# A change to a kernel

A Trainium2 kernel in Tile for eight cores. Each change is traced through the code before it is run; then its result is given, and at the end why.

## The inputs

From the reference program:

~~~python
kernel_name = 'mk_hybrid_d1_jaxref_r8_ff9226'
~~~

The reference program's inputs, by name, type and shape, before any split over the cores:

~~~text
L0_attn_a_x: bfloat16 [1, 1024, 256]
L0_attn_a_norm_w: bfloat16 [256]
L0_attn_a_wq: bfloat16 [2048, 256]
L0_attn_a_wk: bfloat16 [2048, 256]
L0_attn_a_wv: bfloat16 [2048, 256]
L0_attn_a_wo: bfloat16 [256, 2048]
L0_attn_a_qA: bfloat16 [16, 256]
L0_attn_a_qB: bfloat16 [2048, 16]
L0_attn_a_kA: bfloat16 [16, 256]
L0_attn_a_kB: bfloat16 [2048, 16]
L0_attn_a_vA: bfloat16 [16, 256]
L0_attn_a_vB: bfloat16 [2048, 16]
L0_attn_a_oA: bfloat16 [16, 2048]
L0_attn_a_oB: bfloat16 [256, 16]
L0_attn_b_Wq: bfloat16 [256, 2048]
L0_attn_b_Wk: bfloat16 [256, 512]
L0_attn_b_Wv: bfloat16 [256, 512]
L0_attn_b_Wo: bfloat16 [2048, 256]
L0_ffn_gate_w: bfloat16 [16, 256]
L0_ffn_w_gate: bfloat16 [16, 176, 256]
L0_ffn_w_up: bfloat16 [16, 176, 256]
L0_ffn_w_down: bfloat16 [16, 256, 176]
L0_ffn_sw_gate: bfloat16 [352, 256]
L0_ffn_sw_up: bfloat16 [352, 256]
L0_ffn_sw_down: bfloat16 [256, 352]
~~~

## The kernel

This version passes the check below.

~~~python
import numpy as np
import ml_dtypes
import concourse.bass as bass
from concourse import mybir
from concourse.masks import make_identity
BF = mybir.dt.bfloat16
F32 = mybir.dt.float32
I32 = mybir.dt.int32
AF = mybir.ActivationFunctionType
ALU = mybir.AluOpType
AX = mybir.AxisListType
CORES = ("core_a", "core_b", "hbm")
NEG = -1.0e30
NORM_A = 64.0
NORM_B = 512.0
ALL = [list(range(8))]
def input_shard_spec():
    rows = (CORES, None)
    cols = (None, CORES)
    return {
        "L0_attn_a_x": (None, CORES, None),
        "L0_attn_a_wq": rows, "L0_attn_a_wk": rows, "L0_attn_a_wv": rows,
        "L0_attn_a_qB": rows, "L0_attn_a_kB": rows, "L0_attn_a_vB": rows,
        "L0_attn_a_wo": cols, "L0_attn_a_oA": cols,
        "L0_attn_b_Wq": cols, "L0_attn_b_Wk": cols, "L0_attn_b_Wv": cols,
        "L0_ffn_w_gate": (CORES, None, None),
        "L0_ffn_w_up": (CORES, None, None),
        "L0_ffn_w_down": (CORES, None, None),
    }
def _rope(n, half):
    theta = 1.0 / 10000.0 ** (np.arange(half, dtype=np.float32) / half)
    f = np.arange(n, dtype=np.float32)[None, :] * theta[:, None]
    return np.cos(f), np.sin(f)
def _tables():
    bf = ml_dtypes.bfloat16
    c, s = _rope(1024, 64)
    rope_a = np.concatenate([c, c, s, -s], 0).reshape(2, 128, 1024).transpose(1, 0, 2).reshape(128, 2048)
    c, s = _rope(1024, 32)
    cos_b = np.concatenate([c, c, c, c], 0)
    sin_b = np.concatenate([-s, s, -s, s], 0)
    q = np.arange(128)[:, None]
    j = np.arange(192)[None, :]
    m_a = np.where((j >= q + 1) & (j <= q + 64), 0.0, NEG)
    k = np.arange(128)[:, None]
    qq = np.arange(128)[None, :]
    cur = np.where((k <= qq) & (k >= qq - 63), 0.0, NEG)
    prev = np.where(k >= qq[:, :64] + 65, 0.0, NEG)
    mt_a = np.concatenate([cur, prev], 1)
    m_b = np.where(qq <= k, 0.0, NEG)
    mt_b = np.where(k <= qq, 0.0, NEG)
    misc = np.concatenate([m_a, m_a, mt_a, mt_a, m_b, mt_b, mt_b], 1)
    return rope_a.astype(bf), np.concatenate([cos_b, sin_b], 1).astype(bf), misc.astype(bf)
def kernel(tc, ins, outs):
    nc = tc.nc
    pid = nc.sync.partition_id()
    g_ = {k.replace("L0_", ""): v for k, v in ins.items()}
    rope_a_np, rope_b_np, misc_np = _tables()
    rope_a_d = nc.inline_tensor(rope_a_np, name="rope_a_tab")
    rope_b_d = nc.inline_tensor(rope_b_np, name="rope_b_tab")
    misc_d = nc.inline_tensor(misc_np, name="misc_tab")
    order = {mybir.EngineType.PE, mybir.EngineType.Activation, mybir.EngineType.DVE}
    with tc.sbuf_pool(name="const", bufs=1) as cp, tc.sbuf_pool(name="work", bufs=2) as wp, tc.manual_schedule(engines=order):
        early = tc.sbuf_pool(name="early", bufs=1)
        ep = early.__enter__()
        warm = cp.tile([128, 2], F32, name="warm")
        nc.vector.memset(warm[:], 0.0)
        nc.scalar.activation(warm[0:1, 0:1], warm[0:1, 1:2], AF.Exp)
        A3 = ep.tile([128, 4, 256], BF, name="A3")
        nc.vector.memset(A3[:], 0.0)
        BT = ep.tile([128, 4, 2, 128], BF, name="BT")
        nc.vector.memset(BT[:], 0.0)
        ld = nc.sync.dma_start
        x_own = cp.tile([128, 256], BF, name="x_own")
        ld(out=x_own[:], in_=g_["attn_a_x"][0, :, :])
        w3 = cp.tile([128, 3, 2, 256], BF, name="w3")
        B3 = ep.tile([128, 4, 2, 16], BF, name="B3")
        nw = cp.tile([128, 2], BF, name="nw")
        rope_a = ep.tile([128, 2, 1024], BF, name="rope_a")
        rope_src = rope_a_d[:, :].rearrange("p (a n) -> p a n", a=2)
        for i, n in ((1, "k"), (0, "q"), (2, "v")):
            ld(out=B3[:, i, :, :], in_=g_[f"attn_a_{n}B"][:, :].rearrange("(c p) r -> p c r", p=128))
            ld(out=w3[:, i, :, :], in_=g_[f"attn_a_w{n}"][:, :].rearrange("(c p) d -> p c d", p=128))
            ld(out=A3[0:16, i, :], in_=g_[f"attn_a_{n}A"][:, :])
            if i == 1:
                ld(out=nw[:], in_=g_["attn_a_norm_w"][:].rearrange("(c p) -> p c", p=128))
            if i == 0:
                ld(out=rope_a[:, :, 0:512], in_=rope_src[:, :, 0:512])
        wo_n = cp.tile([128, 2, 256], BF, name="wo_n")
        ld(out=B3[:, 3, :, :], in_=g_["attn_a_oB"][:, :].rearrange("(c p) r -> p c r", p=128))
        ld(out=A3[0:16, 3, :], in_=g_["attn_a_oA"][:, :])
        ld(out=wo_n[:], in_=g_["attn_a_wo"][:, :].rearrange("(c p) f -> p c f", p=128))
        gn = {}
        grem = {}
        def load_gu(n):
            t = ep.tile([128, 3, 256], BF, name=f"n_{n}")
            src = g_[f"ffn_w_{n}"][:, :, :].rearrange("e i h -> (e i) h")
            ld(out=t[:, 0:2, :], in_=src[0:256, :].rearrange("(c p) h -> p c h", p=128))
            ld(out=t[0:96, 2, :], in_=src[256:352, :])
            ld(out=t[96:128, 2, :], in_=g_[f"ffn_sw_{n}"][bass.ds(pid * 32, 32), :])
            gn[n] = t
        misc = cp.tile([128, 1152], BF, name="misc")
        mask_a = misc[:, 0:384]
        maskT_a = misc[:, 384:768]
        mask_b = misc[:, 768:896]
        load_gu("gate")
        ld(out=rope_a[:, :, 512:1024], in_=rope_src[:, :, 512:1024])
        load_gu("up")
        ld(out=maskT_a, in_=misc_d[:, 384:768])
        dn = ep.tile([128, 2, 384], BF, name="dn")
        for e in range(2):
            ld(out=dn[:, :, e * 176:(e + 1) * 176], in_=g_["ffn_w_down"][e, :, :].rearrange("(c p) i -> p c i", p=128))
        ld(out=dn[:, :, 352:384], in_=g_["ffn_sw_down"][:, bass.ds(pid * 32, 32)].rearrange("(c p) i -> p c i", p=128))
        for n in ("gate", "up"):
            r = cp.tile([96, 256], BF, name=f"r_{n}")
            ld(out=r[:], in_=g_[f"ffn_sw_{n}"][256:352, :])
            grem[n] = r
        drem = cp.tile([128, 2, 96], BF, name="drem")
        ld(out=drem[:], in_=g_["ffn_sw_down"][:, 256:352].rearrange("(c p) i -> p c i", p=128))
        gw_n = cp.tile([16, 256], BF, name="gw_n")
        ld(out=gw_n[:], in_=g_["ffn_gate_w"][:, :])
        ld(out=mask_a, in_=misc_d[:, 0:384])
        ld(out=mask_b, in_=misc_d[:, 768:896])
        wqb = cp.tile([128, 2, 4, 64], BF, name="wqb")
        ld(out=wqb[:], in_=g_["attn_b_Wq"][:, :].rearrange("(c p) (h j) -> p c h j", p=128, h=4))
        wkb = cp.tile([128, 2, 64], BF, name="wkb")
        ld(out=wkb[:], in_=g_["attn_b_Wk"][:, :].rearrange("(c p) j -> p c j", p=128))
        wvb = cp.tile([128, 2, 64], BF, name="wvb")
        ld(out=wvb[:], in_=g_["attn_b_Wv"][:, :].rearrange("(c p) j -> p c j", p=128))
        rope_b = cp.tile([128, 2, 1024], BF, name="rope_b")
        wob = cp.tile([128, 16, 256], BF, name="wob")
        mhalf = cp.tile([128, 2], F32, name="mhalf")
        nc.gpsimd.memset(mhalf[:], -0.5)
        ident = cp.tile([128, 128], BF, name="ident")
        make_identity(nc, ident[:])
        ones = cp.tile([128, 128], BF, name="ones")
        nc.gpsimd.memset(ones[:], 1.0)
        def stats(x):
            st = wp.tile([128, 6], F32, tag="st", name="st")
            nc.vector.bn_stats(st[:], x)
            mv = wp.tile([128, 2], F32, tag="mv", name="mv")
            nc.vector.bn_aggr(mv[:], st[:])
            return mv
        def rstd(mv):
            ve = wp.tile([128, 1], F32, tag="ve", name="ve")
            nc.vector.tensor_scalar(ve[:], mv[:, 1:2], 1e-5, None, op0=ALU.add)
            r = wp.tile([128, 1], F32, tag="r", name="r")
            nc.gpsimd.tensor_tensor(r[:], ve[:], mhalf[:, 0:1], op=ALU.pow)
            return r
        def gather(dst, src, pat, kind, **kw):
            with tc.collective(replica_groups=ALL, shared_outs=[dst[:]], sems=1, **kw) as cc:
                inc = cc.remote_dma_broadcast_einops(dst[:], src[:], remote_sem=cc.sems[0], **{kind: pat})
                cc.wait_inc(cc.sems[0], inc, acquire=[dst[:]])
        def heat(pp, tag, n, bufs):
            p = pp.tile([128, 512], F32, tag=tag, name="heat", bufs=bufs)
            for _ in range(n):
                nc.tensor.matmul(p[:], ident[:], w3[:, 1, :, :], start=True, stop=True)
        def last_pool():
            return next(i for i in reversed(nc.cur_bb.bb.instructions) if i.engine == mybir.EngineType.Pool)
        woT = cp.tile([128, 8, 2, 256], BF, name="woT")
        GT = cp.tile([128, 8, 2, 384], BF, name="GT")
        UT = cp.tile([128, 8, 2, 384], BF, name="UT")
        DT = cp.tile([128, 8, 3, 256], BF, name="DT")
        gwT = cp.tile([128, 2, 16], F32, name="gwT")
        dremT = cp.tile([96, 256], BF, name="dremT")
        rT = {n: cp.tile([128, 2, 96], BF, name=f"rT_{n}") for n in ("gate", "up")}
        osend = cp.tile([128, 8, 2, 128], BF, name="osend")
        orecv = cp.tile([128, 8, 2, 128], BF, name="orecv")
        xres = cp.tile([128, 256], F32, name="xres")
        with tc.psum_pool(name="p1", bufs=1) as pp:
            def ps(shape, tag, dt=F32, bufs=1):
                return pp.tile(shape, dt, tag=tag, name=tag, bufs=bufs)
            def b_transposed(i, tag, bufs=1):
                pb = ps([16, 2, 128], tag, BF, bufs)
                for c in range(2):
                    nc.tensor.transpose(pb[:, c, :], B3[:, i, c, :], ident[:])
                nc.scalar.activation(BT[0:16, i, :, :], pb[:], AF.Copy, scale=1.0 / 16)
            def fold(dst, w_nat, i, scale, tag):
                p = ps([128, 2, 256], tag, bufs=2)
                for oc in range(2):
                    for rc in range(2):
                        o = p[:, oc, rc * 128:(rc + 1) * 128]
                        nc.tensor.matmul(o, w_nat[:, rc, oc * 128:(oc + 1) * 128], ident[:], start=True, stop=False)
                        nc.tensor.matmul(o, A3[:, i, oc * 128:(oc + 1) * 128], BT[:, i, rc, :], start=False, stop=True)
                for oc in range(2):
                    if scale is None:
                        nc.scalar.copy(dst[:, oc, :], p[:, oc, :])
                    elif oc == 0:
                        nc.scalar.activation(dst[:, oc, :], p[:, oc, :], AF.Copy, scale=scale[:, oc:oc + 1])
                    else:
                        nc.vector.tensor_scalar(dst[:, oc, :], p[:, oc, :], scale[:, oc:oc + 1], None, op0=ALU.mult)
            b_transposed(1, "w")
            b_transposed(0, "o", 2)
            mv = stats(x_own[:])
            vv = wp.tile([128, 2], F32, tag="vv", name="vv")
            nc.vector.tensor_scalar(vv[:, 0:1], mv[:, 1:2], 1.0 + 1e-6, 1e-11, op0=ALU.mult, op1=ALU.add)
            nc.vector.tensor_scalar(vv[:, 1:2], mv[:, 1:2], 1e-5, None, op0=ALU.add)
            rs = wp.tile([128, 2], F32, tag="rs", name="rs")
            nc.gpsimd.tensor_tensor(rs[:], vv[:], mhalf[:], op=ALU.pow)
            h_own = wp.tile([128, 256], BF, tag="h_own", name="h_own")
            nc.vector.tensor_scalar(h_own[:], x_own[:], mv[:, 0:1], rs[:, 0:1], op0=ALU.subtract, op1=ALU.mult)
            pt = ps([128, 2, 128], "pt", BF)
            for c in range(2):
                nc.tensor.transpose(pt[:, c, :], h_own[:, c * 128:(c + 1) * 128], ident[:])
            hT_own = cp.tile([128, 2, 128], BF, name="hT_own")
            nc.vector.tensor_copy(hT_own[:], pt[:])
            hT = cp.tile([128, 8, 2, 128], BF, name="hT")
            gather(hT, hT_own, "R p c f -> S p R c f", "repeat")
            one_c = cp.tile([128, 1], F32, name="one_c")
            nc.gpsimd.memset(one_c[:], 1.0)
            va = ep.tile([128, 8, 2, 130], BF, name="va")
            nc.gpsimd.memset(va[:, :, :, 128:129], 1.0)
            vb = cp.tile([128, 8, 66], BF, name="vb")
            nc.gpsimd.memset(vb[:, :, 64:65], 1.0)
            ident2 = cp.tile([128, 192], BF, name="ident2")
            nc.gpsimd.tensor_copy(ident2[:, 0:128], ident[:])
            nc.gpsimd.tensor_copy(ident2[:, 128:192], ident[:, 0:64])
            ident_f = cp.tile([128, 128], F32, name="ident_f")
            nc.gpsimd.tensor_copy(ident_f[:], ident[:])
            nwf = cp.tile([128, 2, 2], F32, name="nwf")
            nc.scalar.activation(nwf[:, 0, :], nw[:], AF.Copy, scale=128.0 ** -0.25)
            nc.scalar.copy(nwf[:, 1, :], nw[:])
            wT = ep.tile([128, 3, 2, 256], BF, name="wT")
            fold(wT[:, 1, :, :], w3[:, 1, :, :], 1, nwf[:, 0, :], "pj")
            fold(wT[:, 0, :, :], w3[:, 0, :, :], 0, nwf[:, 0, :], "pj")
            woT_own = cp.tile([128, 2, 256], BF, name="woT_own")
            heat(pp, "st", 4, 2)
            KT = ep.tile([128, 2, 1024], BF, name="KT")
            QT = ep.tile([128, 2, 1024], BF, name="QT")
            raws = {}
            sqs = {}
            pool_last = []
            pT_bufs = [ep.tile([128, 2, 256], BF, name=f"pT{i}") for i in range(3)]
            for one in pT_bufs:
                nc.gpsimd.memset(one[:, :, 192:256], 0.0)
            def proj(i, h, g):
                p = ps([128, 512], "pj", bufs=2)
                for dc in range(2):
                    nc.tensor.matmul(p[:], wT[:, i, dc, h * 128:(h + 1) * 128], hT[:, 4 * g:4 * g + 4, dc, :], start=(dc == 0), stop=(dc == 1))
                raw = ep.tile([128, 512], BF, tag="raw", name="raw", bufs=8)
                nc.scalar.copy(raw[:], p[:])
                raws[i, h, g] = raw
                if g or h:
                    t1 = wp.tile([128, 512], BF, tag="t1", name="t1", bufs=6)
                    pool_last.append(nc.gpsimd.tensor_tensor(t1[:], raw[:], rope_a[:, 0, g * 512:(g + 1) * 512], op=ALU.mult))
                    t1s[i, h, g] = t1
            t1s = {}
            t2s = {}
            def rot_m(i, h, g):
                raw, ts = raws[i, h, g], slice(g * 512, (g + 1) * 512)
                t2 = t2s[i, h, g] = wp.tile([128, 512], BF, tag="t2", name="t2", bufs=4)
                if (i, h, g) not in t1s:
                    t1s[i, h, g] = wp.tile([128, 512], BF, tag="t1", name="t1", bufs=6)
                    nc.vector.tensor_tensor(t1s[i, h, g][:], raw[:], rope_a[:, 0, ts], op=ALU.mult)
                nc.vector.tensor_tensor(t2[0:64, :], raw[64:128, :], rope_a[64:128, 1, ts], op=ALU.mult)
                nc.vector.tensor_tensor(t2[64:128, :], raw[0:64, :], rope_a[0:64, 1, ts], op=ALU.mult)
            def rot_a(i, h, g):
                nc.vector.tensor_tensor((QT, KT)[i][:, h, g * 512:(g + 1) * 512], t1s[i, h, g][:], t2s[i, h, g][:], op=ALU.add)
            def square(i, h, g, eng):
                sq = ep.tile([128, 512], BF, tag="sq", name="sq", bufs=8)
                raw = raws[i, h, g]
                if eng is nc.scalar:
                    nc.scalar.activation(sq[:], raw[:], AF.Square)
                else:
                    eng.tensor_tensor(sq[:], raw[:], raw[:], op=ALU.mult)
                sqs[i, h, g] = sq
            def v_proj(t):
                p = ps([128, 256], "pj", bufs=2)
                for dc in range(2):
                    nc.tensor.matmul(p[:], hT[:, t, dc, :], wT[:, 2, dc, :], start=(dc == 0), stop=(dc == 1))
                nc.scalar.copy(va[:, t, :, 0:128], p[:].rearrange("p (h d) -> p h d", h=2))
            wsh = {}
            def prep_gu(n, c):
                if c == 0:
                    wsh[n] = cp.tile([128, 2, 384], BF, name=f"sh_{n}")
                p = ps([128, 3, 128], "w", BF)
                for b in range(3):
                    nc.tensor.transpose(p[:, b, :], gn[n][:, b, c * 128:(c + 1) * 128], ident[:])
                nc.scalar.copy(wsh[n][:, c, :], p[:].rearrange("p a b -> p (a b)"))
            dsh = cp.tile([128, 3, 256], BF, name="dsh")
            def prep_d(b):
                p = ps([128, 2, 128], "w", BF)
                for c in range(2):
                    nc.tensor.transpose(p[:, c, :], dn[:, c, b * 128:(b + 1) * 128], ident[:])
                nc.scalar.copy(dsh[:, b, :], p[:].rearrange("p a b -> p (a b)"))
            def prep_r(n):
                p = ps([128, 2, 96], "w", BF)
                for c in range(2):
                    nc.tensor.transpose(p[:, c, :], grem[n][:, c * 128:(c + 1) * 128], ident[0:96, 0:96])
                nc.vector.tensor_copy(rT[n][:], p[:])
            def prep_misc():
                p = ps([96, 256], "w", BF)
                for c in range(2):
                    nc.tensor.transpose(p[:, c * 128:(c + 1) * 128], drem[:, c, :], ident[:])
                nc.vector.tensor_copy(dremT[:], p[:])
                p = ps([128, 2, 16], "st", BF, 2)
                for c in range(2):
                    nc.tensor.transpose(p[:, c, :], gw_n[:, c * 128:(c + 1) * 128], ident[0:16, 0:16])
                nc.vector.tensor_copy(gwT[:], p[:])
            live = {}
            def score_mms(st, t, last):
                q = slice(t * 128, (t + 1) * 128)
                nc.tensor.matmul(st[:].rearrange("p a b -> p (a b)"), ident[:], maskT_a, start=True, stop=False, skip_group_check=True)
                for h in range(2):
                    nc.tensor.matmul(st[:, h, 0:128], KT[:, h, q], QT[:, h, q], start=False, stop=last, skip_group_check=True)
                    if t:
                        nc.tensor.matmul(st[:, h, 128:192], KT[:, h, (t - 1) * 128:t * 128], QT[:, h, t * 128:t * 128 + 64], start=False, stop=last, skip_group_check=True)
            def st_s(t):
                st = ps([128, 2, 192], "st", bufs=2)
                score_mms(st, t, True)
                pT = pT_bufs[t % 3]
                nc.scalar.activation(pT[:, :, 0:192], st[:], AF.Exp)
                live[t] = pT
            def st_c(t):
                pT = live[t]
                o = ps([128, 2, 130], "o", bufs=2)
                for h in range(2):
                    nc.tensor.matmul(o[:, h, 0:129], pT[:, h, 0:128], va[:, t, h, 0:129], start=True, stop=(t == 0))
                    if t:
                        nc.tensor.matmul(o[:, h, 0:129], pT[:, h, 128:256], va[:, t - 1, h, 0:129], start=False, stop=True)
                rc = wp.tile([128, 2], F32, tag="rc", name="rc")
                nc.vector.reciprocal(rc[:], o[:, :, 128])
                live[t] = (o, rc)
            def st_n(t):
                o, rc = live[t]
                on = wp.tile([128, 2, 128], BF, tag="on", name="on", bufs=3)
                nc.vector.tensor_tensor(on[:], o[:, :, 0:128], rc[:].unsqueeze(2).to_broadcast([128, 2, 128]), op=ALU.mult)
                live[t] = on
            def st_d(t):
                on = live[t]
                pt = ps([128, 2, 128], "pt", BF)
                for h in range(2):
                    nc.tensor.transpose(pt[:, h, :], on[:, h, :], ident[:])
                nc.scalar.copy(osend[:, t, :, :], pt[:])
            wq2 = cp.tile([128, 2, 4, 128], BF, name="wq2")
            wk2 = cp.tile([128, 2, 128], BF, name="wk2")
            def norms():
                nmp = ps([128, 8, 4], "st", bufs=2)
                for g in range(2):
                    for i, h in HEADS:
                        for t in range(4):
                            nc.tensor.matmul(nmp[:, 4 * g + t, 2 * i + h:2 * i + h + 1], sqs[i, h, g][:, t * 128:(t + 1) * 128], ones[:, 0:1], start=True, stop=True, skip_group_check=True)
                nmax = wp.tile([128, 1], F32, tag="nmax", name="nmax")
                nc.vector.reduce_max(nmax[:], nmp[:].rearrange("p a b -> p (a b)"), axis=AX.X)
                viol = wp.tile([128, 1], BF, tag="viol", name="viol")
                nc.vector.tensor_scalar(viol[:], nmax[:], NORM_A, None, op0=ALU.is_gt)
                return viol
            HEADS = ((1, 0), (0, 0), (1, 1), (0, 1))
            K0, Q0, K1, Q1 = HEADS
            def spread(items, stream):
                with tc.collective(replica_groups=ALL, shared_outs=[d[:] for d, _ in items], sems=len(items), stream=stream) as cc:
                    for k, (dst, src) in enumerate(items):
                        inc = cc.remote_dma_broadcast_einops(dst[:], src[:], remote_sem=cc.sems[k], repeat="R p c f -> S p R c f")
                        cc.wait_inc(cc.sems[k], inc, acquire=[dst[:]])
            proj(*K0, 0)
            proj(*Q0, 0)
            rot_m(*K0, 0)
            proj(*K1, 0)
            prep_gu("gate", 0)
            proj(*Q1, 0)
            prep_gu("gate", 1)
            rot_m(*Q0, 0)
            rot_a(*K0, 0)
            b_transposed(2, "o", 2)
            b_transposed(3, "o", 2)
            proj(*K0, 1)
            rot_m(*K1, 0)
            rot_a(*Q0, 0)
            fold(woT_own, wo_n, 3, None, "st")
            proj(*Q0, 1)
            rot_m(*Q1, 0)
            rot_a(*K1, 0)
            proj(*K1, 1)
            prep_gu("up", 0)
            fold(wT[:, 2, :, :], w3[:, 2, :, :], 2, nwf[:, 1, :], "st")
            proj(*Q1, 1)
            prep_gu("up", 1)
            rot_m(*K0, 1)
            rot_a(*Q1, 0)
            v_proj(0)
            v_proj(1)
            spread([(GT, wsh["gate"]), (woT, woT_own), (UT, wsh["up"])], "w")
            sent = last_pool()
            st_s(0)
            v_proj(2)
            rot_m(*Q0, 1)
            rot_a(*K0, 1)
            v_proj(3)
            st_s(1)
            st_c(0)
            v_proj(4)
            rot_m(*K1, 1)
            rot_a(*Q0, 1)
            st_n(0)
            v_proj(5)
            with tc.issue_after(pool_last[-1].ins), tc.issue_after(sent):
                for i, h, g in (K0 + (0,), Q0 + (0,), K0 + (1,), Q0 + (1,), K1 + (1,), Q1 + (1,)):
                    square(i, h, g, nc.gpsimd)
                xhat = wp.tile([128, 256], F32, tag="xhat", name="xhat")
                nc.gpsimd.tensor_scalar(xhat[:], x_own[:], mv[:, 0:1], rs[:, 1:2], op0=ALU.subtract, op1=ALU.mult)
                nc.gpsimd.tensor_tensor(xres[:], xhat[:], x_own[:], op=ALU.add)
            st_s(2)
            st_c(1)
            rot_m(*Q1, 1)
            rot_a(*K1, 1)
            st_n(1)
            st_d(0)
            v_proj(6)
            v_proj(7)
            st_s(3)
            st_c(2)
            rot_a(*Q1, 1)
            st_n(2)
            st_d(1)
            st_c(3)
            st_n(3)
            for i, h in HEADS[2:]:
                square(i, h, 0, nc.vector)
            st_s(4)
            st_d(2)
            st_s(5)
            st_d(3)
            prep_r("gate")
            st_c(4)
            prep_r("up")
            st_s(6)
            st_n(4)
            st_c(5)
            prep_d(0)
            st_s(7)
            st_d(4)
            st_n(5)
            st_c(6)
            prep_d(1)
            st_d(5)
            st_n(6)
            st_c(7)
            viol = norms()
            st_n(7)
            st_d(6)
            prep_d(2)
            heat(pp, "pj", 1, 2)
            pv = ps([1, 1], "st", bufs=2)
            nc.tensor.matmul(pv[:], viol[:], ones[:, 0:1], start=True, stop=True)
            flag = wp.tile([1, 1], I32, tag="flag", name="flag")
            nc.vector.tensor_copy(flag[:], pv[:])
            st_d(7)
            prep_misc()
            heat(pp, "pj", 5, 2)
            fv = nc.values_load(flag[0:1, 0:1], min_val=0, max_val=128)
            def with_max(t, q, k, v, dst):
                lo = 0 if t else 64
                s = ps([128, 2, 192], "st", bufs=2)
                for h in range(2):
                    nc.tensor.matmul(s[:, h, lo:192], ident[:], mask_a[:, h * 192 + lo:(h + 1) * 192], start=True, stop=False)
                    nc.tensor.matmul(s[:, h, lo:192], q[:, h, :], k[:, h, 64 + lo:256], start=False, stop=True)
                nm = wp.tile([128, 2], F32, tag="nm", name="nm")
                nc.vector.tensor_reduce(nm[:], s[:, :, lo:192], axis=AX.X, op=ALU.max, negate=True)
                dg = wp.tile([128, 2, 192], BF, tag="dg", name="dg")
                for h in range(2):
                    nc.vector.tensor_scalar(dg[:, h, :], ident2[:], nm[:, h:h + 1], None, op0=ALU.mult)
                n = 192 if t else 128
                st = ps([128, 2, 192], "st", bufs=2)
                nc.tensor.matmul(st[:].rearrange("p a b -> p (a b)"), ident[:], maskT_a, start=True, stop=False, skip_group_check=True)
                for h in range(2):
                    nc.tensor.matmul(st[:, h, 0:128], k[:, h, 128:256], q[:, h, :], start=False, stop=False, skip_group_check=True)
                    if t:
                        nc.tensor.matmul(st[:, h, 128:192], k[:, h, 0:128], q[:, h, 0:64], start=False, stop=False, skip_group_check=True)
                nc.tensor.matmul(st[:].rearrange("p a b -> p (a b)"), ones[:], dg[:].rearrange("p a b -> p (a b)"), start=False, stop=True, skip_group_check=True)
                pT = pT_bufs[0]
                nc.scalar.activation(pT[:, :, 0:n], st[:, :, 0:n], AF.Exp)
                o = ps([128, 2, 130], "o", bufs=2)
                for h in range(2):
                    nc.tensor.matmul(o[:, h, 0:129], pT[:, h, 0:128], v[:, 1, h, 0:129], start=True, stop=(t == 0))
                    if t:
                        nc.tensor.matmul(o[:, h, 0:129], pT[:, h, 128:256], v[:, 0, h, 0:129], start=False, stop=True)
                rc = wp.tile([128, 2], F32, tag="rc", name="rc")
                nc.vector.reciprocal(rc[:], o[:, :, 128])
                live["f"] = (o, rc)
                st_n("f")
                pt = ps([128, 2, 128], "pt", BF)
                for h in range(2):
                    nc.tensor.transpose(pt[:, h, :], live["f"][:, h, :], ident[:])
                nc.scalar.copy(dst, pt[:])
            with tc.If(fv > 0):
                def window(first, last, q0, v0):
                    q = ep.tile([128, 2, 128], BF, name="fq")
                    k = ep.tile([128, 2, 256], BF, name="fk")
                    v = ep.tile([128, 2, 2, 130], BF, name="fv")
                    nc.vector.tensor_copy(q[:], q0)
                    nc.vector.tensor_copy(k[:, :, 256 - last:256], first)
                    nc.vector.tensor_copy(v[:, 2 - last // 128:2, :, 0:129], v0)
                    return q, k, v
                with_max(0, *window(KT[:, :, 0:128], 128, QT[:, :, 0:128], va[:, 0:1, :, 0:129]), osend[:, 0, :, :])
                with tc.For_i(1, 8, 1) as i:
                    q, k, v = window(KT[:, :, bass.ds(i * 128 - 128, 256)], 256, QT[:, :, bass.ds(i * 128, 128)], va[:, bass.ds(i - 1, 2), :, 0:129])
                    with_max(1, q, k, v, osend[:, bass.ds(i, 1), :, :].rearrange("p a c f -> p (a c) f"))
        early.__exit__(None, None, None)
        late = tc.sbuf_pool(name="late", bufs=1)
        lp = late.__enter__()
        def open_y(pp, base):
            y = pp.tile([128, 256], F32, tag="y", name="y")
            nc.tensor.matmul(y[:], ident_f[:], base[:], start=True, stop=False)
            return y
        def out_proj(y, o_all, w_all):
            for r in range(16):
                nc.tensor.matmul(y[:], o_all[:, r // 2, r % 2, :], w_all(r), start=False, stop=(r == 15))
        def ffn(pp, y, after_stats=None):
            heat(pp, "g", 5, 2)
            mv = stats(y[:])
            xc = wp.tile([128, 256], F32, tag="fxc", name="fxc")
            nc.vector.tensor_scalar(xc[:], y[:], mv[:, 0:1], None, op0=ALU.subtract)
            r = rstd(mv)
            if after_stats is not None:
                after_stats(xc)
            pt = pp.tile([128, 2, 128], F32, tag="hT", name="xT", bufs=2)
            for c in range(2):
                nc.tensor.transpose(pt[:, c, :], xc[:, c * 128:(c + 1) * 128], ident_f[:])
            xb = wp.tile([128, 2, 128], BF, tag="fxb", name="fxb")
            nc.scalar.copy(xb[:], pt[:])
            xf = wp.tile([128, 2, 128], F32, tag="fxf", name="fxf")
            nc.vector.tensor_copy(xf[:], pt[:])
            live = {}
            def gate(k):
                n = 96 if k == 0 else 384
                g = pp.tile([128, 512], F32, tag="g", name="g", bufs=2)
                for dc in range(2):
                    nc.tensor.matmul(g[:, 0:n], xb[:, dc, :], rT["gate"][:, dc, :] if k == 0 else GT[:, k - 1, dc, :], start=(dc == 0), stop=(dc == 1))
                live["g", k] = g
            def up(k):
                n = 96 if k == 0 else 384
                u = pp.tile([128, 512], F32, tag="u", name="u", bufs=3)
                for dc in range(2):
                    nc.tensor.matmul(u[:, 0:n], xb[:, dc, :], rT["up"][:, dc, :] if k == 0 else UT[:, k - 1, dc, :], start=(dc == 0), stop=(dc == 1))
                live["u", k] = u
            def silu(k):
                n = 96 if k == 0 else 384
                sg = wp.tile([128, 384], BF, tag="sg", name="sg", bufs=6)
                nc.scalar.activation(sg[:, 0:n], live["g", k][:, 0:n], AF.Silu, scale=r[:])
                live["s", k] = sg
            def hold_u(k):
                us = wp.tile([128, 384], BF, tag="us", name="us", bufs=3)
                nc.scalar.copy(us[:], live["u", k][:, 0:384])
                live["u", k] = us
            def mul_t(k):
                u, sg = live["u", k], live["s", k]
                h = wp.tile([128, 384], BF, tag="h", name="h", bufs=3)
                if k == 0:
                    nc.vector.scalar_tensor_tensor(h[:, 0:96], sg[:, 0:96], r[:], u[:, 0:96], op0=ALU.mult, op1=ALU.mult)
                else:
                    R = k - 1
                    for (a, b, sc) in ((0, 176, cw[:, 2 * R:2 * R + 1]), (176, 352, cw[:, 2 * R + 1:2 * R + 2]), (352, 384, r[:])):
                        nc.vector.scalar_tensor_tensor(h[:, a:b], sg[:, a:b], sc, u[:, a:b], op0=ALU.mult, op1=ALU.mult)
                nb, m = (1, 96) if k == 0 else (3, 128)
                p = pp.tile([128, 3, 128], BF, tag="hT", name="hT", bufs=2)
                for b in range(nb):
                    nc.tensor.transpose(p[0:m, b, :], h[:, b * 128:b * 128 + m], ident[:])
                ht = wp.tile([128, 3, 128], BF, tag="ht", name="ht", bufs=3)
                nc.scalar.copy(ht[0:m, 0:nb, :], p[0:m, 0:nb, :])
                live["h", k] = ht
            def down(k):
                ht = live["h", k]
                if k == 0:
                    nc.tensor.matmul(y[:], ht[0:96, 0, :], dremT[:], start=False, stop=True, skip_group_check=True)
                else:
                    for b in range(3):
                        nc.tensor.matmul(y[:], ht[:, b, :], DT[:, k - 1, b, :], start=False, stop=False, skip_group_check=True)
            seq = [1, 2, 3, 4, 5, 6, 7, 8, 0]
            gate(1)
            lg = pp.tile([128, 16], F32, tag="hT", name="lg", bufs=2)
            for c in range(2):
                nc.tensor.matmul(lg[:], xf[:, c, :], gwT[:, c, :], start=(c == 0), stop=(c == 1))
            up(1)
            gate(2)
            up(2)
            rh = wp.tile([128, 2], F32, tag="rh", name="rh")
            nc.vector.tensor_scalar(rh[:, 0:1], r[:], 0.5, None, op0=ALU.mult)
            m8 = wp.tile([128, 8], F32, tag="m8", name="m8")
            nc.vector.max(m8[:], lg[:])
            nmx = wp.tile([128, 1], F32, tag="nmx", name="nmx")
            nc.vector.tensor_scalar(nmx[:], m8[:, 0:1], rh[:, 0:1], -1.0, op0=ALU.mult, op1=ALU.mult)
            silu(1)
            hold_u(1)
            th = wp.tile([128, 16], F32, tag="th", name="th")
            nc.scalar.activation(th[:], lg[:], AF.Tanh, bias=nmx[:], scale=rh[:, 0:1])
            silu(2)
            hold_u(2)
            gate(3)
            silu(3)
            up(3)
            hold_u(3)
            for k in (4, 5):
                gate(k)
                silu(k)
                up(k)
            nc.vector.memset(m8[:, 4:8], 3.0e38)
            rep = wp.tile([128, 16], F32, tag="rep", name="rep")
            nc.vector.match_replace(rep[:], m8[:], lg[:], -3.0e38)
            sel = wp.tile([128, 16], F32, tag="sel", name="sel")
            nc.vector.tensor_tensor(sel[:], rep[:], lg[:], op=ALU.not_equal)
            den = wp.tile([128, 16], F32, tag="den", name="den")
            nc.vector.tensor_scalar(den[:], th[:], -1.0, 1.0, op0=ALU.mult, op1=ALU.add)
            es = wp.tile([128, 16], F32, tag="es", name="es")
            nc.vector.scalar_tensor_tensor(es[:], th[:], 1.0, sel[:], op0=ALU.add, op1=ALU.mult)
            nc.vector.reciprocal(den[:], den[:])
            sume = wp.tile([128, 1], F32, tag="sume", name="sume")
            nc.vector.scalar_tensor_tensor(es[:], es[:], 1.0, den[:], op0=ALU.mult, op1=ALU.mult, accum_out=sume[:])
            rsum = wp.tile([128, 1], F32, tag="rsum", name="rsum")
            nc.vector.reciprocal(rsum[:], sume[:])
            cw = wp.tile([128, 16], F32, tag="cw", name="cw")
            nc.vector.tensor_scalar(cw[:], es[:], rsum[:], r[:], op0=ALU.mult, op1=ALU.mult)
            mul_t(1)
            mul_t(2)
            down(1)
            for step in range(5, 12):
                if step < 9:
                    gate(seq[step])
                    silu(seq[step])
                    up(seq[step])
                if step - 3 < 9:
                    mul_t(seq[step - 3])
                if step - 4 < 9:
                    down(seq[step - 4])
            down(seq[8])
            return live["h", 0]
        with tc.psum_pool(name="p2", bufs=1) as pp:
            y = open_y(pp, xres)
            gather(orecv, osend, "R p S c f -> S p R c f", "rearrange")
            nc.scalar.activation(warm[0:1, 0:1], osend[0:1, 7, 1, 0:1], AF.Silu)
            with tc.issue_after(last_pool()):
                spread([(DT, dsh)], "d")
                nc.gpsimd.tensor_copy(wk2[:, :, 0:64], wkb[:])
                nc.gpsimd.tensor_copy(wk2[:, :, 64:96], wkb[:, :, 32:64])
                nc.gpsimd.tensor_copy(wk2[:, :, 96:128], wkb[:, :, 0:32])
                nc.gpsimd.tensor_copy(wq2[:, :, :, 0:64], wqb[:])
                nc.gpsimd.tensor_copy(wq2[:, :, :, 64:96], wqb[:, :, :, 32:64])
                nc.gpsimd.tensor_copy(wq2[:, :, :, 96:128], wqb[:, :, :, 0:32])
            out_proj(y, orecv, lambda r: woT[:, r // 2, r % 2, :])
            def fetch_b(x):
                nc.vector.tensor_copy(rope_b[0:1, 0, 0:1], x[0:1, 0:1])
                nc.vector.tensor_copy(wob[0:1, 0, 0:1], x[0:1, 0:1])
            last = ffn(pp, y, fetch_b)
            ld(out=rope_b[:], in_=rope_b_d[:, :].rearrange("p (a n) -> p a n", a=2))
            ld(out=wob[:], in_=g_["attn_b_Wo"][:, :].rearrange("(c p) d -> p c d", p=128))
            rope_k = lp.tile([128, 1024], BF, name="rope_k")
            nc.gpsimd.tensor_copy(rope_k[0:64, :], rope_b[0:64, 0, :])
            nc.gpsimd.tensor_copy(rope_k[64:128, :], rope_b[64:128, 1, :])
            nc.scalar.activation(warm[0:1, 1:2], last[0:1, 0, 0:1], AF.Exp)
            heat(pp, "g", 6, 2)
            mv = stats(y[:])
            r = rstd(mv)
            xn = wp.tile([128, 256], BF, tag="bxn", name="bxn")
            nc.vector.tensor_scalar(xn[:], y[:], mv[:, 0:1], r[:], op0=ALU.subtract, op1=ALU.mult)
            pt = pp.tile([128, 2, 128], BF, tag="hT", name="bxT", bufs=2)
            for c in range(2):
                nc.tensor.transpose(pt[:, c, :], xn[:, c * 128:(c + 1) * 128], ident[:])
            bT_own = cp.tile([128, 2, 128], BF, name="bT_own")
            nc.vector.tensor_copy(bT_own[:], pt[:])
            x2 = cp.tile([128, 256], F32, name="x2")
            nc.vector.tensor_copy(x2[:], y[:])
            bT = hT
            gather(bT, bT_own, "R p c f -> S p R c f", "repeat")
            heat(pp, "g", 8, 2)
        Kb = lp.tile([128, 1024], BF, name="Kb")
        Qs = lp.tile([128, 8, 4, 128], BF, name="Qs")
        sq_k = lp.tile([128, 1024], BF, name="sq_k")
        sq_q = lp.tile([128, 8, 4, 128], BF, name="sq_q")
        osend2, orecv2 = osend, orecv
        ORDER = [7, 6, 0, 5, 1, 4, 2, 3]
        with tc.psum_pool(name="p3", bufs=1) as pp:
            def k_mm(t0, nt):
                n = nt * 128
                p = pp.tile([128, 512], F32, tag="pj", name="pj", bufs=2)
                for dc in range(2):
                    nc.tensor.matmul(p[:, 0:n], wk2[:, dc, :], bT[:, t0:t0 + nt, dc, :], start=(dc == 0), stop=(dc == 1))
                return p
            def k_mul(t0, nt, p):
                n = nt * 128
                tt = wp.tile([128, 512], BF, tag="t2", name="tk", bufs=4)
                nc.vector.tensor_tensor(tt[:, 0:n], p[:, 0:n], rope_k[:, t0 * 128:t0 * 128 + n], op=ALU.mult)
                return tt
            def k_add(t0, nt, tt):
                ts, n = slice(t0 * 128, (t0 + nt) * 128), nt * 128
                for d in range(2):
                    nc.vector.tensor_tensor(Kb[64 * d:64 * d + 64, ts], tt[0:64, 0:n], tt[64:128, 0:n], op=ALU.add)
            def q_mm(t):
                p = pp.tile([128, 4, 128], F32, tag="pj", name="qq", bufs=2)
                for h in range(4):
                    for dc in range(2):
                        nc.tensor.matmul(p[:, h, :], wq2[:, dc, h, :], bT[:, t, dc, :], start=(dc == 0), stop=(dc == 1))
                return p
            def q_mul(t, p):
                nc.vector.tensor_tensor(Qs[:, t, :, :], p[:], rope_k[:, t * 128:(t + 1) * 128].unsqueeze(1).to_broadcast([128, 4, 128]), op=ALU.mult)
            def q_tile(t):
                q_mul(t, q_mm(t))
            def v_mm(t0, nt):
                p = pp.tile([128, 4, 64], F32, tag="pj", name="pj", bufs=2)
                for t in range(nt):
                    for dc in range(2):
                        nc.tensor.matmul(p[:, t, :], bT[:, t0 + t, dc, :], wvb[:, dc, :], start=(dc == 0), stop=(dc == 1))
                nc.scalar.copy(vb[:, t0:t0 + nt, 0:64], p[:, 0:nt, :])
            def square_k():
                nc.vector.tensor_tensor(sq_k[:], Kb[:], Kb[:], op=ALU.mult)
            def square_q(t):
                nc.vector.tensor_tensor(sq_q[:, t, :, :], Qs[:, t, :, :], Qs[:, t, :, :], op=ALU.mult)
            def chunks(t):
                if t == 7:
                    return [[0, 1], [2, 3], [7, 6], [5, 4]]
                kbs = list(range(t, -1, -1))
                return [kbs[i:i + 2] for i in range(0, t + 1, 2)]
            def score(t, kbs, bias=None):
                st = pp.tile([128, 2, 512], F32, tag="stb", name="stb", bufs=2)
                n = len(kbs)
                q = Qs[:, t, :, :].rearrange("p h q -> p (h q)")
                for j, kb in enumerate(kbs):
                    nc.tensor.matmul(st[:, j, :], Kb[:, kb * 128:(kb + 1) * 128], q, start=True, stop=(bias is None))
                    if bias is not None:
                        nc.tensor.matmul(st[:, j, :], ones[:], bias[:].rearrange("p a b -> p (a b)"), start=False, stop=True)
                pT = wp.tile([128, 2, 512], BF, tag="pTb", name="pTb", bufs=4)
                nc.scalar.activation(pT[:, 0:n, :], st[:, 0:n, :], AF.Exp, scale=0.125)
                if kbs[0] == t:
                    d = pT[:, 0, :].rearrange("p (h q) -> p h q", h=4)
                    nc.gpsimd.affine_select(out=d, in_=d, pattern=[[0, 4], [1, 128]], compare_op=ALU.is_ge, fill=0.0, base=0, channel_multiplier=-1)
                return pT
            acc = {}
            def open_o(t):
                bank = pp.tile([128, 512], F32, tag="o", name="o", bufs=2)
                acc[t] = bank[:, 0:264].rearrange("p (h d) -> p h d", h=4), bank[:, 264:392].bitcast(BF).rearrange("p (c q) -> p c q", c=2)
                return acc[t][0]
            def values(t, kbs, pT):
                flat = [kb for c in chunks(t) for kb in c]
                o = open_o(t) if kbs[0] == flat[0] else acc[t][0]
                for j, kb in enumerate(kbs):
                    for h in range(4):
                        nc.tensor.matmul(o[:, h, 0:65], pT[:, j, h * 128:(h + 1) * 128], vb[:, kb, 0:65], start=(kb == flat[0] and h == 0), stop=(kb == flat[-1]), skip_group_check=True)
            def finish_o(t):
                o = acc[t][0]
                rc = wp.tile([128, 4], F32, tag="rcb", name="rcb")
                nc.vector.reciprocal(rc[:], o[:, :, 64])
                on = wp.tile([128, 4, 64], BF, tag="onb", name="onb")
                nc.vector.tensor_tensor(on[:], o[:, :, 0:64], rc[:].unsqueeze(2).to_broadcast([128, 4, 64]), op=ALU.mult)
                return on
            def send_o(t, on, dst=None):
                pt = acc[t][1]
                for c in range(2):
                    nc.tensor.transpose(pt[:, c, :], on[:, 2 * c:2 * c + 2, :].rearrange("p a b -> p (a b)"), ident[:])
                nc.vector.tensor_copy(osend2[:, t, :, :] if dst is None else dst, pt)
            nmp = {}
            def norms_k():
                nmp["p"] = pp.tile([128, 8, 5], F32, tag="pj", name="nmb", bufs=2)
                for t in range(8):
                    nc.tensor.matmul(nmp["p"][:, t, 4:5], sq_k[:, t * 128:(t + 1) * 128], ones[:, 0:1], start=True, stop=True, skip_group_check=True)
            def norms_q(ts):
                for t in ts:
                    for h in range(4):
                        nc.tensor.matmul(nmp["p"][:, t, h:h + 1], sq_q[:, t, h, :], ones[:, 0:1], start=True, stop=True, skip_group_check=True)
            def norms_b():
                nmax = wp.tile([128, 1], F32, tag="nmax", name="nmax")
                nc.vector.reduce_max(nmax[:], nmp["p"][:].rearrange("p a b -> p (a b)"), axis=AX.X)
                viol = wp.tile([128, 1], BF, tag="viol", name="viol")
                nc.vector.tensor_scalar(viol[:], nmax[:], NORM_B, None, op0=ALU.is_gt)
                nmp["v"] = viol
            def flag_b():
                pv = pp.tile([1, 1], F32, tag="pj", name="pv", bufs=2)
                nc.tensor.matmul(pv[:], nmp["v"][:], ones[:, 0:1], start=True, stop=True)
                flag = wp.tile([1, 1], I32, tag="flag", name="flag")
                nc.vector.tensor_copy(flag[:], pv[:])
                nmp["f"] = flag
            todo = [(t, kbs) for t in ORDER for kbs in chunks(t)]
            extra = {}
            def at(i, f):
                extra.setdefault(i, []).append(f)
            p0 = k_mm(0, 2)
            p7 = q_mm(7)
            tk0 = k_mul(0, 2, p0)
            raw = wp.tile([128, 4, 128], BF, tag="raw2", name="raw2", bufs=2)
            nc.scalar.copy(raw[:], p7[:])
            p2 = k_mm(2, 2)
            k_add(0, 2, tk0)
            q_mul(7, raw)
            tk2 = k_mul(2, 2, p2)
            p4 = k_mm(4, 4)
            v_mm(0, 4)
            keep = {}
            def grab(k, f):
                keep[k] = f()
            at(0, lambda: k_add(2, 2, tk2))
            at(0, lambda: grab("k4", lambda: k_mul(4, 4, p4)))
            at(0, lambda: v_mm(4, 4))
            at(1, lambda: k_add(4, 4, keep["k4"]))
            at(1, lambda: q_tile(6))
            for i, t in ((4, 0), (6, 5), (8, 1), (10, 4), (12, 2), (14, 3)):
                at(i, lambda t=t: q_tile(t))
            at(3, square_k)
            for i, t in ((5, 7), (7, 6), (9, 0), (11, 5), (12, 1), (13, 4), (15, 2), (15, 3)):
                at(i, lambda t=t: square_q(t))
            at(15, norms_k)
            at(15, lambda: norms_q((7, 6)))
            at(16, lambda: norms_q((0, 5, 1, 4)))
            at(17, lambda: norms_q((2, 3)))
            at(17, norms_b)
            at(18, flag_b)
            pend = []
            fin = []
            def drain_one():
                t, kbs, pT = pend.pop(0)
                values(t, kbs, pT)
                if kbs == chunks(t)[-1]:
                    fin.append((i, t, finish_o(t)))
            fv2 = None
            for i, (t, kbs) in enumerate(todo):
                pend.append((t, kbs, score(t, kbs)))
                if fin and fin[0][0] < i - 1:
                    send_o(*fin.pop(0)[1:])
                for f in extra.get(i, ()):
                    f()
                if len(pend) > 2:
                    drain_one()
                if i == len(todo) - 1:
                    fv2 = nc.values_load(nmp["f"][0:1, 0:1], min_val=0, max_val=128)
            while pend:
                drain_one()
            heat(pp, "pj", 1, 2)
            while fin:
                send_o(*fin.pop(0)[1:])
            heat(pp, "pj", 3, 2)
            with tc.If(fv2 > 0):
                late_r = lp.tile([128, 1920], BF, name="late_r")
                late_c = lp.tile([128, 1920], BF, name="late_c")
                for m, pattern, base, mult in ((late_r, -1, 896, 1), (late_c, 1, -896, -1)):
                    nc.gpsimd.memset(m[:], 0.0)
                    nc.gpsimd.affine_select(out=m[:], in_=m[:], pattern=[[pattern, 1920]], compare_op=ALU.is_ge, fill=NEG, base=base, channel_multiplier=mult)
                with tc.For_i(0, 8, 1) as i:
                    qt = lp.tile([128, 4, 128], BF, name="qt")
                    nc.vector.tensor_copy(qt[:], Qs[:, bass.ds(i, 1), :, :].rearrange("p a h q -> p (a h) q"))
                    row = lp.tile([128, 2, 512], BF, name="row")
                    nc.vector.tensor_copy(row[:].rearrange("p a b -> p (a b)"), late_r[:, bass.ds(896 - i * 128, 1024)])
                    col = lp.tile([128, 8, 128], BF, name="col")
                    nc.vector.tensor_copy(col[:].rearrange("p a b -> p (a b)"), late_c[:, bass.ds(i * 128, 1024)])
                    nm = wp.tile([128, 4], F32, tag="nmb", name="nmb")
                    for x in range(4):
                        s = pp.tile([128, 2, 512], F32, tag="stb", name="stb", bufs=2)
                        for k in range(2):
                            nc.tensor.matmul(s[:, k, :], qt[:, x, :], Kb[:, k * 512:(k + 1) * 512], start=True, stop=False)
                            nc.tensor.matmul(s[:, k, :], ident[:], row[:, k, :], start=False, stop=True)
                        nc.vector.tensor_reduce(nm[:, x:x + 1], s[:].rearrange("p a b -> p (a b)"), axis=AX.X, op=ALU.max, negate=True)
                    dg = wp.tile([128, 4, 128], BF, tag="dgb", name="dgb")
                    for x in range(4):
                        nc.vector.tensor_scalar(dg[:, x, :], ident[:], nm[:, x:x + 1], None, op0=ALU.mult)
                    o = open_o("f")
                    for c in range(4):
                        st = pp.tile([128, 2, 512], F32, tag="stb", name="stb", bufs=2)
                        for j in range(2):
                            m = 2 * c + j
                            kb = 7 - m
                            nc.tensor.matmul(st[:, j, :], Kb[:, kb * 128:(kb + 1) * 128], qt[:].rearrange("p h q -> p (h q)"), start=True, stop=False)
                            nc.tensor.matmul(st[:, j, :], ones[:], dg[:].rearrange("p h q -> p (h q)"), start=False, stop=False)
                            nc.tensor.matmul(st[:, j, :], ident[:], col[:, m, :].unsqueeze(1).to_broadcast([128, 4, 128]), start=False, stop=True)
                        pT = wp.tile([128, 2, 512], BF, tag="pTb", name="pTb", bufs=4)
                        nc.scalar.activation(pT[:], st[:], AF.Exp, scale=0.125)
                        for j in range(2):
                            kb = 7 - 2 * c - j
                            for h in range(4):
                                nc.tensor.matmul(o[:, h, 0:65], pT[:, j, h * 128:(h + 1) * 128], vb[:, kb, 0:65], start=(kb == 7 and h == 0), stop=(kb == 0), skip_group_check=True)
                    send_o("f", finish_o("f"), osend2[:, bass.ds(i, 1), :, :].rearrange("p a c f -> p (a c) f"))
        with tc.psum_pool(name="p4", bufs=1) as pp:
            y = open_y(pp, x2)
            gather(orecv2, osend2, "R p S c f -> S p R c f", "rearrange")
            nc.scalar.activation(warm[0:1, 0:1], osend2[0:1, 7, 1, 0:1], AF.Silu)
            heat(pp, "g", 3, 2)
            out_proj(y, orecv2, lambda r: wob[:, r, :])
            ffn(pp, y)
            x4 = [cp.tile([64, 256], BF, name=f"x4_{c}") for c in range(2)]
            nc.vector.tensor_copy(x4[0][:], y[0:64, :])
            nc.scalar.copy(x4[1][:], y[64:128, :])
            every = [lp.tile([64, 8, 256], BF, name=f"every{c}") for c in range(2)]
            with tc.collective(replica_groups=ALL, shared_outs=[e[:] for e in every], sems=2) as cc:
                for c in range(2):
                    inc = cc.remote_dma_broadcast_einops(every[c][:], x4[c][:], remote_sem=cc.sems[c], repeat="R p f -> S p R f")
                    cc.wait_inc(cc.sems[c], inc, acquire=[every[c][:]])
            dst = outs[0][0, :, :].rearrange("(r c p) d -> c p r d", c=2, p=64)
            for c in range(2):
                nc.sync.dma_start(out=dst[c], in_=every[c][:])
        late.__exit__(None, None, None)
~~~

## The check

Each version is built for the chip and then run in the instruction-level simulator with its race detector on. The run must end, and the outputs must be finite and agree with the reference within bounds. A version can fail by a data race, a semaphore race, a deadlock, NaN or inf, wrong values, a read of memory that it has not written, or a refusal by the build. The simulator fills memory that was never written with NaN and refuses most reads of bytes that still belong to an earlier tile. Tile gives a tile its slot at its first write; tiles of one tag take their slots in the order in which the code first writes them, while other ready work may be reordered; a deadlock over slots is found when the kernel is built.

## Change 1, to the kernel above

~~~diff
--- before.py
+++ after.py
@@ -141,10 +141,8 @@
             nc.vector.bn_aggr(mv[:], st[:])
             return mv
         def rstd(mv):
-            ve = wp.tile([128, 1], F32, tag="ve", name="ve")
-            nc.vector.tensor_scalar(ve[:], mv[:, 1:2], 1e-5, None, op0=ALU.add)
             r = wp.tile([128, 1], F32, tag="r", name="r")
-            nc.gpsimd.tensor_tensor(r[:], ve[:], mhalf[:, 0:1], op=ALU.pow)
+            nc.gpsimd.tensor_scalar(r[:], mv[:, 1:2], 1e-5, -0.5, op0=ALU.add, op1=ALU.pow)
             return r
         def gather(dst, src, pat, kind, **kw):
             with tc.collective(replica_groups=ALL, shared_outs=[dst[:]], sems=1, **kw) as cc:
@@ -788,15 +786,14 @@
             at(0, lambda: v_mm(4, 4))
             at(1, lambda: k_add(4, 4, keep["k4"]))
             at(1, lambda: q_tile(6))
-            for i, t in ((4, 0), (6, 5), (8, 1), (10, 4), (12, 2), (14, 3)):
+            for i, t in ((3, 0), (5, 5), (7, 1), (9, 4), (11, 2), (12, 3)):
                 at(i, lambda t=t: q_tile(t))
-            at(3, square_k)
-            for i, t in ((5, 7), (7, 6), (9, 0), (11, 5), (12, 1), (13, 4), (15, 2), (15, 3)):
+            at(2, square_k)
+            for i, t in ((3, 7), (4, 6), (6, 0), (7, 5), (9, 1), (11, 4), (13, 2), (14, 3)):
                 at(i, lambda t=t: square_q(t))
-            at(15, norms_k)
-            at(15, lambda: norms_q((7, 6)))
-            at(16, lambda: norms_q((0, 5, 1, 4)))
-            at(17, lambda: norms_q((2, 3)))
+            at(16, norms_k)
+            at(16, lambda: norms_q((7, 6, 0)))
+            at(17, lambda: norms_q((5, 1, 4, 2, 3)))
             at(17, norms_b)
             at(18, flag_b)
             pend = []
@@ -809,10 +806,10 @@
             fv2 = None
             for i, (t, kbs) in enumerate(todo):
                 pend.append((t, kbs, score(t, kbs)))
-                if fin and fin[0][0] < i - 1:
-                    send_o(*fin.pop(0)[1:])
                 for f in extra.get(i, ()):
                     f()
+                if fin:
+                    send_o(*fin.pop(0)[1:])
                 if len(pend) > 2:
                     drain_one()
                 if i == len(todo) - 1:
~~~

### Trace

1. The hunks, in diff order.
   - Hunk 1 (`rstd`): drops the tile `ve` and its DVE add. `r` is now written by one GpSimd `tensor_scalar` from `mv[:, 1:2]` with immediates 1e-5 and -0.5, add then pow. It touches tags `ve`, `r`, `mv` and the Pool queue.
   - Hunk 2: moves `q_tile`, `square_k`, `square_q`, `norms_k` and `norms_q` to other trips. It touches `Qs`, `Kb`, `sq_k`, `sq_q` and PSUM tag `pj`.
   - Hunk 3: moves `send_o` after the extras, with condition `if fin` in place of the two-trip lag. It touches PSUM tag `o`, tag `onb` and `osend2`.

2. Hunk 1, operands. `r` is [128, 1] F32 in `wp`; `mv` is [128, 2] F32 in `wp`, so both are SBUF. GpSimd has no PSUM port per the Trainium skill's PSUM page; does any operand lie there? `stats(y[:])` reads PSUM on DVE, but its result `mv` is SBUF, so none does. GpSimd already runs a two-op `tensor_scalar` in `nc.gpsimd.tensor_scalar(xhat[:], x_own[:], ...)`, and GpSimd already runs `ALU.pow` in `nc.gpsimd.tensor_tensor(rs[:], vv[:], mhalf[:], op=ALU.pow)`. The combination, pow as op1 with an immediate, is printed nowhere else, and the Trainium skill does not say whether it is allowed on GpSimd. This stays as a residual risk on the build, not a finding.

3. Hunk 1, values. Old: (var + 1e-5) by DVE, then pow with `mhalf`, which holds -0.5. New: (var + 1e-5) ^ -0.5 in one instruction, fp32 in and out. The order op0 then op1 gives the same expression. Variance is non-negative and 1e-5 is added before the power, so the base is positive and no NaN arises. `mhalf` is still written by its memset and still read by `rs`. `ve` has no other reader; `vv` is a different tile.

4. Hunk 1, ordering and slots. `bn_aggr` on DVE writes `mv`, and Pool now reads it directly. That is a cross-engine RAW on a Tile tile, so a semaphore is generated. Does the longer Pool read of `mv` endanger its two slots? Calls in order: `x_own` (slot 0), first ffn (slot 1), the p2 tail (slot 0), second ffn (slot 1). Slot 0 needs the Pool `xhat` done, as it did before. The p2 tail's `xn` reads `mv` and `r` on DVE after the power. The next use of slot 1 comes long after the first ffn's power. Nothing in this chain waits on later work.

5. Trip numbering for hunk 2. `ORDER = [7, 6, 0, 5, 1, 4, 2, 3]`; chunk counts are 4, 4, 1, 3, 1, 3, 2, 2, in all 20. So t=7 is i 0–3, t=6 is 4–7, t=0 is 8, t=5 is 9–11, t=1 is 12, t=4 is 13–15, t=2 is 16–17, t=3 is 18–19.

6. Is each `Qs[:, t]` written before the score that reads it? `score` runs first in each trip, so `q_tile(t)` must lie in an earlier trip. t=6: trip 1, read at 4. t=0: 3, read at 8. t=5: 5, read at 9. t=1: 7, read at 12. t=4: 9, read at 13. t=2: 11, read at 16. t=3: 12, read at 18. t=7 is written before the loop by `q_mul(7, raw)`. Every one precedes its read.

7. Squares. `square_k` at 2 reads all of `Kb`: columns 0–255 are added before the loop, 256–511 at trip 0, 512–1023 by `k_add(4, 4, ...)` at trip 1. Complete by trip 2. `square_q`: 7 at 3; 6 at 4 (q at 1); 0 at 6 (q at 3); 5 at 7 (q at 5); 1 at 9 (q at 7); 4 at 11 (q at 9); 2 at 13 (q at 11); 3 at 14 (q at 12). Each square follows its writer on DVE. Tile tracks the same-engine RAW, which matters because the VectorE page warns that program order alone does not make such a read safe. Every read here is of bytes already written.

8. Norms. At 16, in registration order: `norms_k`, which makes the tile, then `norms_q((7, 6, 0))`. At 17: `norms_q((5, 1, 4, 2, 3))`, then `norms_b`. Are all 40 columns written before `reduce_max`? Column 4 for eight t, columns 0–3 for 7, 6, 0, 5, 1, 4, 2, 3: eight tiles. None missing. Each matmul has start and stop both True on its own column, so bits cleared by a neighbour's `first_mm` do no harm. `flag_b` at 18 reads `nmp["v"]` set at 17; `values_load` at i=19 reads `nmp["f"]` set at 18.

9. Tag `pj`, two slots. The last q tiles come at trips 11 and 12 and are read by `q_mul` in the same trip. `nmb` comes at 16, `pv` at 18, then `heat` after the loop. `heat`'s first takes the slot of `nmb`, whose reader `reduce_max` is at 17; its second takes that of `pv`, read by the flag copy at 18. All releases precede in program order on ordered engines.

10. Hunk 3, `fin` by hand. From i=2 each trip drains todo[i-2].
    - i=5 drains todo 3: t=7 finishes. i=6: `send_o(7)`, then todo 4 opens t=6.
    - i=9: t=6 finishes. i=10: send 6, then todo 8 opens and finishes t=0.
    - i=11: send 0, then t=5 opens. i=13: t=5 finishes. i=14: send 5, t=1 opens and finishes.
    - i=15: send 1, t=4 opens. i=17: t=4 finishes. i=18: send 4, t=2 opens.
    - i=19: t=2 finishes. The tail then drains todo 18 and 19 for t=3 and sends 2 and 3.
    Every t is sent exactly once.

11. Tag `o`, two slots: does any open need a third bank? At most the tail holds two, t=2 and t=3; t=4 was sent at 18. Earlier, each send comes before the next open. No slot cycle. Tag `onb`, two slots: t=2 and t=3 at most. It fits.

12. Could the earlier send corrupt the bank? The transposes write float columns 264–391 of the bank while `finish_o` reads columns 0–259. The PE write and DVE read share a bank, so collision is the question. The transposes read `on`, which `finish_o` computes from `o`, so PE starts after both DVE reads of that bank. The copy of `pt` follows the transposes. The cleared bits belong to an accumulation already stopped at `kb == flat[-1]`. Closed by the data dependence.

13. Could PE and DVE block each other with the new order? In a trip PE runs score, extras, transposes, values; DVE runs the extras, the `pt` copy, then `finish_o`. Each wait points to an earlier program position: the transposes wait on the previous trip's `on`, and `q_mm` on an earlier `q_mul`. `affine_select` on Pool depends only on its Exp. No cycle forms.

14. Weighing. The schedule moves keep every producer ahead of its reader, banks stay within two, and `osend2` is fully written before the last gather. The riskiest new access is the PE transpose into an `o` bank one trip after `finish_o`, closed by `nc.tensor.transpose(pt[:, c, :], on[...])` reading `on`. The remaining doubt is the build's acceptance of pow as second op on GpSimd, where the printed code shows both halves legal separately. The forecast is a pass.

Verdict before the run: it passes the check (chance of passing: 86 in 100).

### Result

The version was refused by the build.

~~~text
AssertionError: tensor_scalar on nc.gpsimd: op0=add and op1=pow must each be one of bypass, add, subtract, mult, max, min, is_equal, is_gt, is_ge, is_le, is_lt, the Pool engine's TENSOR_SCALAR op set (neuron-cc: NCC_IXCG966 "Instruction engine check failed (Pool)"; a bit-vector op pair is a Vector-engine-only form there, NCC_IBIR766). not_equal and the bit-vector ops run on nc.vector.tensor_scalar; divide, pow, mod and abs_max on neither engine's tensor_scalar
~~~

## Trying a fix

The build stops at `op0=add and op1=pow` in a `tensor_scalar` on `nc.gpsimd`: pow is outside the op set that the message lists, and it is legal in neither engine's `tensor_scalar`. Hunk 1 wrote that pair in `rstd`. Step 2 raised this doubt but weighed it as a small risk; it took legality from `xhat`, whose ops are subtract and mult, and from `rs`, whose pow is in a `tensor_tensor`. A repair can supply pow through `tensor_tensor` with `mhalf`, and a listed op for the add. Moving the call to `nc.vector` would not help. Both instructions can stay on GpSimd, with the sum held in `r`, so neither `ve` nor the DVE add returns. All callers share `rstd`; no other printed `tensor_scalar` names pow.

~~~diff
--- before.py
+++ after.py
@@ -143,5 +143,6 @@
         def rstd(mv):
             r = wp.tile([128, 1], F32, tag="r", name="r")
-            nc.gpsimd.tensor_scalar(r[:], mv[:, 1:2], 1e-5, -0.5, op0=ALU.add, op1=ALU.pow)
+            nc.gpsimd.tensor_scalar(r[:], mv[:, 1:2], 1e-5, None, op0=ALU.add)
+            nc.gpsimd.tensor_tensor(r[:], r[:], mhalf[:, 0:1], op=ALU.pow)
             return r
         def gather(dst, src, pat, kind, **kw):
~~~

Add is in the listed set, and the kernel that passed used pow in this `tensor_tensor` form. The in-place step reads and writes the same [128, 1] words, and Tile orders it after the add. No tile or slot is added. What remains is the single-op form on GpSimd and the moved `norms`, `square_q` and `send_o` calls, which the build error hid; a recount of slots and writers finds no fault there. Chance of passing: 88 in 100.

The patched version passed the check.

The run confirms that the build accepts both GpSimd instructions, the in-place power included, and that the moved squares, norms and sends pass together; the patched version was not run on a chip. The patch cures the fault for the check. It gives up the single instruction for add and power, but keeps `ve` and its DVE add out of `rstd`.

## Why change 1 failed

The deciding rule comes from the message: each op of a GpSimd `tensor_scalar` must belong to that instruction's own set, whatever the shapes, memory or values. Before the change `rstd` kept within it, since the DVE `tensor_scalar` did only the add and the power was a GpSimd `tensor_tensor` that read its exponent from `mhalf`, which a memset fills with -0.5.

On a chip. The build refuses this version, so no program exists and nothing reaches a chip.

The trace in hindsight. Step 2 went wrong, and step 14 repeated it. Step 2 left the combination as "a residual risk on the build, not a finding"; step 14 leaned on "the printed code shows both halves legal separately". That assumed that an ALU op accepted in one instruction is accepted in another. The printed code gave a hint: both powers use `tensor_tensor` on `nc.gpsimd`, and the tile `mhalf` is kept only to hold -0.5. Constant exponents as immediates would have made that tile needless.

Step 12 has a small slip: `finish_o` reads the bank up to column 262 (3 × 66 + 64), not 259. The transposes begin at column 264, so the two still do not overlap. The recounted trips of steps 5 to 10 hold, and the patched version passed with them.

To carry over. When a change folds an ALU op into another instruction on an engine, check the op against that instruction's own set on that engine; `pow` accepted in GpSimd `tensor_tensor` says nothing of `tensor_scalar`. A constant tile kept only to feed such an op is a reason to suspect that the immediate form is refused.
